# A change to a kernel

A Trainium2 kernel in Tile for eight cores. Each change is traced through the code before it is run; then its result is given, and at the end why.

## The inputs

From the reference program:

~~~python
kernel_name = 'mk_xattn_seq_d2_seqx_r4_fa158f'
~~~

The reference program's inputs, by name, type and shape, before any split over the cores:

~~~text
x: bfloat16 [64, 256, 256]
ctx_1024: bfloat16 [64, 77, 256]
L0_xattn_wq: bfloat16 [256, 1024]
L0_xattn_wk: bfloat16 [256, 1024]
L0_xattn_wv: bfloat16 [256, 1024]
L0_xattn_wo: bfloat16 [1024, 256]
L0_xattn_norm_w: bfloat16 [256]
L1_xattn_mq_w: bfloat16 [16, 256, 16]
L1_xattn_mq_b: bfloat16 [16, 16]
L1_xattn_mk_w: bfloat16 [16, 256, 16]
L1_xattn_mk_b: bfloat16 [16, 16]
L1_xattn_mv_w: bfloat16 [16, 256, 16]
L1_xattn_mv_b: bfloat16 [16, 16]
L1_xattn_m_proj_w: bfloat16 [256, 256]
L1_xattn_m_proj_b: bfloat16 [256]
L1_xattn_cq_w: bfloat16 [16, 256, 16]
L1_xattn_cq_b: bfloat16 [16, 16]
L1_xattn_ck_w: bfloat16 [16, 256, 16]
L1_xattn_ck_b: bfloat16 [16, 16]
L1_xattn_cv_w: bfloat16 [16, 256, 16]
L1_xattn_cv_b: bfloat16 [16, 16]
L1_xattn_c_proj_w: bfloat16 [256, 256]
L1_xattn_c_proj_b: bfloat16 [256]
L1_xattn_f_w1: bfloat16 [256, 1024]
L1_xattn_f_b1: bfloat16 [1024]
L1_xattn_f_w2: bfloat16 [1024, 256]
L1_xattn_f_b2: bfloat16 [256]
L1_xattn_ln1_g: bfloat16 [256]
L1_xattn_ln1_b: bfloat16 [256]
L1_xattn_ln2_g: bfloat16 [256]
L1_xattn_ln2_b: bfloat16 [256]
L1_xattn_ln3_g: bfloat16 [256]
L1_xattn_ln3_b: bfloat16 [256]
~~~

## The kernel

This version passes the check below.

~~~python
from contextlib import ExitStack
from concourse import mybir
import concourse.bass as bass
BF = mybir.dt.bfloat16
F32 = mybir.dt.float32
A = mybir.AluOpType
AF = mybir.ActivationFunctionType
AX = mybir.AxisListType
NEG = -1.0e30
NB = 8
SHIFT = 64.0
SAFE = 1.0e30
REST = (4, 7, 11, 20, 28, 40)
ORDER = (
    "0000101111022000012200210101100021100011001110311110222231220331400221344402223001422110223312031125"
    "0342550551002410441401000225311332513024214303411413502330332144423144044105513600246360122031204711"
    "2331505222153516000403120111123451234425536774535445567275275223665624332643257747343233542222645366"
    "2345674355674473746767776546667377467374533463576347634544663455333345673456677545544446777645665766"
    "5765767666577576557657775656757655556756676667767666676777777777"
)
def input_shard_spec():
    c = ("core_a", "core_b", "hbm")
    return {"x": (c, None, None), "ctx_1024": (c, None, None)}
def kernel(tc, ins, outs):
    nc = tc.nc
    out = outs[0]
    x_in, ctx_in = ins["x"], ins["ctx_1024"]
    L0 = lambda n: ins["L0_xattn_" + n]
    L1 = lambda n: ins["L1_xattn_" + n]
    with ExitStack() as outer:
        cp = outer.enter_context(tc.sbuf_pool(name="const", bufs=1))
        inner = ExitStack()
        psc = inner.enter_context(tc.psum_pool(name="sc", bufs=2))
        pmm = inner.enter_context(tc.psum_pool(name="mm", bufs=4))
        wp = inner.enter_context(tc.sbuf_pool(name="work", bufs=2))
        def mm_tile(dtype=F32):
            return pmm.tile([128, 512 if dtype == F32 else 1024], dtype, name="mm", tag="mm")
        def evac(eng, dst, src, bias=None, scale=None, relu=False):
            if eng == "v":
                if scale is not None and bias is not None:
                    nc.vector.tensor_scalar(dst, src, scale, bias, op0=A.mult, op1=A.add)
                elif scale is not None:
                    nc.vector.tensor_scalar(dst, src, scale, None, op0=A.mult)
                elif bias is not None and relu:
                    nc.vector.tensor_scalar(dst, src, bias, 0.0, op0=A.add, op1=A.max)
                elif bias is not None:
                    nc.vector.tensor_scalar(dst, src, bias, None, op0=A.add)
                else:
                    nc.vector.tensor_copy(dst, src)
            else:
                kw = {}
                if scale is not None:
                    kw["scale"] = scale
                if bias is not None:
                    kw["bias"] = bias
                func = AF.Relu if relu else (AF.Identity if kw else AF.Copy)
                nc.scalar.activation(dst, src, func, **kw)
        K = {}
        wp_p = [3]
        aw = {}
        voff = {}
        SC = lambda: psc.tile([128, 2, 512], F32, name="sc", tag="sc")
        def load_w(eng, ap, kt, n, name):
            t = cp.tile([128, kt, n], BF, name=name)
            eng.dma_start(out=t[:], in_=ap.rearrange("(p k) n -> p k n" if kt == 2 else "(k p) n -> p k n", p=128))
            return t
        def load_hw(eng, ap, name):
            t = cp.tile([128, 16, 2, 16], BF, name=name) if name[-1] == "v" else wp.tile([128, 16, 2, 16], BF, name=name, tag="qu", bufs=7)
            eng.dma_start(out=t[:].rearrange("p h k d -> p h (k d)"), in_=ap.rearrange("h (p k) d -> p h (k d)", k=2))
            return t
        def load_pw(eng, ap, name):
            t = cp.tile([128, 2, 256], BF, name=name)
            eng.dma_start(out=t[:], in_=ap.rearrange("(k p) n -> p k n", p=128))
            return t
        def vgroup(pre, i):
            fl = lambda k: (f"{pre}{k}b", L1(f"{pre}{k}_b").rearrange("h d -> (h d)"), 2)
            return [(f"g{i}", L1(f"ln{i}_g"), 2), (f"b{i}", L1(f"ln{i}_b"), 2), fl("q"), fl("k"), fl("v")]
        vecs = [("nw", L0("norm_w"), 2)] + vgroup("m", 1) + vgroup("c", 2)
        vecs += [("g3", L1("ln3_g"), 2), ("b3", L1("ln3_b"), 2), ("fb1", L1("f_b1"), 8)]
        nvec = sum(n for _, _, n in vecs)
        vec_bf = cp.tile([128, nvec], BF, name="vec_bf")
        vec = cp.tile([128, nvec], F32, name="vec")
        off = 0
        for name, ap, n in vecs:
            voff[name] = off
            off += n
        V = lambda name, k: vec[:, voff[name] + k : voff[name] + k + 1]
        def load_vec(eng, i):
            name, ap, n = vecs[i]
            pat = "(p k) -> p k" if name[0] in "gn" or name in ("b1", "b2", "b3") else "(k p) -> p k"
            eng.dma_start(out=vec_bf[:, voff[name] : voff[name] + n], in_=ap.rearrange(pat, p=128))
        x_tiles = {}
        def load_x(b):
            t = wp.tile([128, 2, 256], BF, name="xbf", tag="xbf", bufs=4)
            nc.sync.dma_start(out=t[:], in_=x_in[b].rearrange("(j q) d -> q j d", q=128))
            x_tiles[b] = t
        ident = cp.tile([128, 128], BF, name="ident")
        nc.gpsimd.memset(ident[:], 1.0)
        nc.gpsimd.affine_select(out=ident[:], in_=ident[:], pattern=[[-1, 128]], compare_op=A.is_equal, fill=0.0, base=0, channel_multiplier=1)
        mhalf = cp.tile([128, 4], F32, name="mhalf")
        nc.vector.memset(mhalf[:], -0.5)
        load_x(0)
        load_x(1)
        load_x(2)
        ctx_n = cp.tile([77, 8, 256], BF, name="ctx_n")
        nc.scalar.dma_start(out=ctx_n[:], in_=ctx_in.rearrange("b k d -> k b d"))
        wk = load_w(nc.sync, L0("wk"), 2, 1024, "wk")
        load_vec(nc.scalar, 0)
        wq = load_w(nc.sync, L0("wq"), 2, 1024, "wq")
        wv = load_w(nc.scalar, L0("wv"), 2, 1024, "wv")
        K["wo"] = load_w(nc.sync, L0("wo"), 8, 256, "wo")
        rowb = cp.tile([1, 3, 256], BF, name="rowb")
        for i, pre in enumerate("mc"):
            for k in range(5):
                load_vec(nc.sync, 1 + 5 * i + k)
            for k in "qkv":
                aw[pre + k] = load_hw(nc.sync, L1(pre + k + "_w"), "w_" + pre + k)
            aw[pre + "p"] = load_pw(nc.sync, L1(pre + "_proj_w"), "w_" + pre + "p")
            nc.sync.dma_start(out=rowb[:, i, :], in_=L1(pre + "_proj_b").rearrange("(o n) -> o n", o=1))
        for k in range(11, 14):
            load_vec(nc.sync, k)
        K["f1"] = load_w(nc.sync, L1("f_w1"), 2, 1024, "f1")
        K["f2"] = load_w(nc.sync, L1("f_w2"), 8, 256, "f2")
        nc.sync.dma_start(out=rowb[:, 2, :], in_=L1("f_b2").rearrange("(o n) -> o n", o=1))
        va0 = []
        for i in range(3):
            t = cp.tile([77, 16, 65], BF, name=f"va0{i}")
            nc.vector.memset(t[:, :, 64:65], 1.0)
            va0.append(t)
        ctxT = cp.tile([128, 2, 616], BF, name="ctxT")
        def setup_ctx():
            for k in range(2):
                ps = mm_tile(BF)
                for b in range(8):
                    nc.tensor.transpose(ps[:, b * 128 : b * 128 + 77], ctx_n[:, b, k::2], ident[:77, :77])
                (nc.scalar.copy if k else nc.vector.tensor_copy)(ctxT[:, k, :].rearrange("p (b c) -> p b c", c=77), ps[:].rearrange("p (b c) -> p b c", c=128)[:, :, 0:77])
        def setup_rest():
            for nm, n in (("m", 256), ("c", 77)):
                K["qs_" + nm] = [cp.tile([128, 4, 256], BF, name=f"qs_{nm}{i}") for i in range(3)]
                K["ks_" + nm] = [cp.tile([128, 4, n], BF, name=f"ks_{nm}{i}") for i in range(3)]
            K["va_m"] = [cp.tile([128, 2, 16, 17], BF, name=f"vam{i}") for i in range(3)]
            K["va_c"] = [cp.tile([77, 16, 17], BF, name=f"vac{i}") for i in range(3)]
            for i in range(3):
                nc.vector.memset(K["qs_m"][i][:], 0.0)
                nc.gpsimd.memset(K["ks_m"][i][:], 1.0)
            yield
            ones_row = cp.tile([1, 128], BF, name="ones_row")
            nc.gpsimd.memset(ones_row[:], 1.0)
            K["brow"] = brow = cp.tile([128, 3, 256], F32, name="brow")
            mkS = cp.tile([128, 4, 128], BF, name="mkS")
            mkN = cp.tile([16, 128], BF, name="mkN")
            i32r = cp.tile([128, 32], BF, name="i32r")
            i16r = cp.tile([16, 16, 16], BF, name="i16r")
            bmask = cp.tile([128, 8, 16], BF, name="bmask")
            K["mkS"], K["mkN"], K["i32r"], K["i16r"], K["bmask"] = mkS, mkN, i32r, i16r, bmask
            nc.vector.memset(mkS[:], 0.0)
            nc.vector.memset(mkN[:], 0.0)
            for t in (i32r, i16r, bmask):
                nc.vector.memset(t[:], 1.0)
            nc.gpsimd.affine_select(out=mkN[:], in_=mkN[:], pattern=[[1, 128]], compare_op=A.is_ge, fill=NEG, base=0, channel_multiplier=-1)
            nc.gpsimd.affine_select(out=i16r[:], in_=i16r[:], pattern=[[0, 16], [-1, 16]], compare_op=A.is_equal, fill=0.0, base=0, channel_multiplier=1)
            nc.gpsimd.affine_select(out=bmask[:], in_=bmask[:], pattern=[[-16, 8], [0, 16]], compare_op=A.is_ge, fill=0.0, base=0, channel_multiplier=1)
            nc.gpsimd.affine_select(out=bmask[:], in_=bmask[:], pattern=[[16, 8], [0, 16]], compare_op=A.is_ge, fill=0.0, base=15, channel_multiplier=-1)
            for h in range(4):
                sl = slice(32 * h, 32 * h + 32)
                nc.gpsimd.affine_select(out=mkS[sl], in_=mkS[sl], pattern=[[32, 4], [-1, 128]], compare_op=A.is_ge, fill=NEG, base=0, channel_multiplier=1)
                nc.gpsimd.affine_select(out=i32r[sl], in_=i32r[sl], pattern=[[-1, 32]], compare_op=A.is_equal, fill=0.0, base=0, channel_multiplier=1)
            yield
            for i in range(3):
                nc.vector.memset(K["va_m"][i][:, :, :, 16:17], 1.0)
                nc.vector.memset(K["va_c"][i][:, :, 16:17], 1.0)
                nc.vector.memset(K["qs_c"][i][:], 0.0)
                nc.gpsimd.memset(K["ks_c"][i][:], 1.0)
            yield
            nc.vector.tensor_copy(vec[:, 2:12], vec_bf[:, 2:12])
            bvb = cp.tile([128, 4, 128], BF, name="bvb")
            def pack(pre):
                for k in "qk":
                    w = cp.tile([128, 2, 256], BF, name="pk_" + pre + k)
                    nc.gpsimd.tensor_copy(w[:].rearrange("p k (h d) -> p h k d", d=16), aw[pre + k][:])
                    aw[pre + k] = w
            def row(i):
                if i < 2:
                    for k in range(2):
                        nc.vector.tensor_copy(bvb[:, 2 * i + k, :], V("mc"[i] + "vb", k).to_broadcast([128, 128]))
                ps = mm_tile()
                nc.tensor.matmul(ps[:, 0:256], lhsT=ones_row[:], rhs=rowb[:, i, :], start=True, stop=(i == 2))
                if i < 2:
                    for k in range(2):
                        nc.tensor.matmul(ps[:, 0:256], lhsT=bvb[:, 2 * i + k, :], rhs=aw["mc"[i] + "p"][:, k, :], start=False, stop=(k == 1))
                nc.vector.tensor_copy(brow[:, i, :], ps[:, 0:256])
            pack("m")
            yield
            row(0)
            yield
            pack("c")
            nc.vector.tensor_copy(vec[:, 12:], vec_bf[:, 12:])
            row(1)
            row(2)
            yield
        def transpose_in(xh, gname, bname):
            xT = wp.tile([128, 2, 256], BF, name="xT", tag="xT", bufs=4)
            ps = mm_tile(BF)
            for k in range(2):
                for tt in range(2):
                    nc.tensor.transpose(ps[:, k * 256 + tt * 128 : k * 256 + tt * 128 + 128], xh[:, tt, k::2], ident[:])
            for k in range(2):
                evac("a" if k else "v", xT[:, k, :], ps[:, k * 256 : k * 256 + 256], scale=V(gname, k), bias=None if bname is None else V(bname, k))
            return xT
        def stats(x):
            st = wp.tile([128, 2, 6], F32, name="st", tag="st", bufs=4)
            mv = wp.tile([128, 2, 2], F32, name="mv", tag="mv", bufs=4)
            for tt in range(2):
                nc.vector.bn_stats(st[:, tt, :], x[:, tt, :])
                nc.vector.bn_aggr(mv[:, tt, :], st[:, tt, :])
            return mv
        def rstd_of(v, eps):
            r = wp.tile([128, 2], F32, name="rstd", tag="rstd", bufs=4)
            t = wp.tile([128, 2], F32, name="rstd_a", tag="rstd_a", bufs=4)
            nc.vector.tensor_scalar(t[:], v, eps, None, op0=A.add)
            nc.gpsimd.tensor_tensor(r[:], t[:], mhalf[:, 0:2], op=A.pow)
            return r
        def layer_norm_h(x):
            mv = stats(x)
            r = rstd_of(mv[:, :, 1], 1e-5)
            xh = wp.tile([128, 2, 256], BF, name="xh", tag="xh", bufs=4)
            for tt in range(2):
                nc.vector.tensor_scalar(xh[:, tt, :], x[:, tt, :], mv[:, tt, 0:1], r[:, tt : tt + 1], op0=A.subtract, op1=A.mult)
            return xh
        def spread(src, dsts, n):
            for dst in dsts:
                for t in range(2):
                    nc.sync.dma_start(
                        out=dst[0::2].rearrange("p (m t) c -> p m t c", m=2)[:, :, t, :],
                        in_=src[64 * t : 64 * t + 64, :, :n],
                    )
        def sampled_c(qu, ku, qs, causal):
            kbd = wp.tile([128, 2, 8, 16], BF, name="kbd", tag="kbd", bufs=3)
            nc.gpsimd.tensor_tensor(
                kbd[:], ku[:, :, 0:16].unsqueeze(2).to_broadcast([128, 2, 8, 16]),
                K["bmask"][:].unsqueeze(1).to_broadcast([128, 2, 8, 16]), op=A.mult)
            yield (2, "m", 300, [("v", 600)], 300)
            negm = wp.tile([128, 2, 16], BF, name="negm", tag="negm", bufs=3)
            ps = mm_tile()
            for tt in range(2):
                cz = causal and tt == 0
                if cz:
                    nc.tensor.matmul(ps[:, 0:256], lhsT=K["mkN"][:], rhs=K["i16r"][:].rearrange("p h c -> p (h c)"), start=True, stop=False)
                for m in range(2):
                    o_ = tt * 256 + m * 128
                    nc.tensor.matmul(ps[:, o_ : o_ + 128], lhsT=qu[:, m, tt * 128 : tt * 128 + 128], rhs=kbd[:, m].rearrange("p h c -> p (h c)"), start=not cz, stop=(m == 1 or not cz))
            nc.vector.tensor_reduce(negm[:], ps[:].rearrange("p (t h c) -> p t h c", t=2, c=16), axis=AX.X, op=A.max, negate=True)
            yield (2, "m", 140, [("v", 340)], 3500)
            pt = mm_tile(BF)
            for tt in range(2):
                nc.tensor.transpose(pt[:16, tt * 128 : tt * 128 + 128], negm[:, tt, :], ident[:])
            ct = wp.tile([16, 256], BF, name="ct", tag="ct", bufs=3)
            nc.vector.tensor_scalar(ct[:], pt[:16, :256], -4.0 * SHIFT, None, op0=A.add)
            for s in range(4):
                nc.sync.dma_start(out=qs[1::32, s, :], in_=ct[4 * s : 4 * s + 4, :])
        def proj(oT, w, kt, res, res_dtype, tag):
            y = wp.tile([128, 2, 256], res_dtype, name=tag, tag="y" if tag == "y" else "xr", bufs=3 if tag == "y" else 5)
            ps = mm_tile()
            for t in range(2):
                for k in range(kt):
                    nc.tensor.matmul(ps[:, t * 256 : t * 256 + 256], lhsT=oT[:, k, t * 128 : t * 128 + 128], rhs=w[:, k, :], start=(k == 0), stop=(k == kt - 1))
            nc.vector.tensor_tensor(y[:], ps[:].rearrange("p (t d) -> p t d", t=2), res[:], op=A.add)
            return y
        def add_row(x, i):
            xb = wp.tile([128, 2, 256], F32, name="xb", tag="xb", bufs=4)
            nc.gpsimd.tensor_tensor(xb[:], x[:], K["brow"][:, i, :].unsqueeze(1).to_broadcast([128, 2, 256]), op=A.add)
            return xb
        recs = cp.tile([128, NB, 96], F32, name="recs")
        def norm_out(ps, nh, w, dst, b, c0):
            rec = recs[:, b, c0 : c0 + nh]
            v = ps[:, : nh * (w + 1)].rearrange("p (h c) -> p h c", c=w + 1)
            nc.vector.reciprocal(rec, v[:, :, w])
            nc.vector.tensor_tensor(dst, v[:, :, 0:w], rec.unsqueeze(2).to_broadcast([128, nh, w]), op=A.mult)
        flag_i = cp.tile([1, 1], mybir.dt.int32, name="flag_i")
        crossed = []
        def share_flag():
            lim = cp.tile([128, 2], F32, name="lim")
            flat = recs[:].rearrange("p b c -> p (b c)")
            nc.vector.tensor_reduce(lim[:, 0:1], flat, axis=AX.X, op=A.max)
            nc.vector.tensor_reduce(lim[:, 1:2], flat, axis=AX.X, op=A.min)
            bad = cp.tile([128, 2], F32, name="bad")
            nc.vector.tensor_scalar(bad[:, 0:1], lim[:, 0:1], SAFE, None, op0=A.is_gt)
            nc.vector.tensor_scalar(bad[:, 1:2], lim[:, 1:2], 1.0 / SAFE, None, op0=A.is_lt)
            mine = cp.tile([128, 16], BF, name="mine")
            every = cp.tile([128, 8, 16], BF, name="every")
            nc.vector.tensor_tensor(mine[:], bad[:, 0:1].to_broadcast([128, 16]), bad[:, 1:2].to_broadcast([128, 16]), op=A.add)
            with tc.collective(replica_groups=[list(range(8))], shared_outs=[every[:]], sems=1) as cc:
                (recv,) = cc.sems
                inc = cc.remote_dma_broadcast_einops(every[:], mine[:], remote_sem=recv, repeat="R p f -> S p R f")
                cc.wait_inc(recv, inc, acquire=[every[:]])
            ones_c = cp.tile([128, 1], BF, name="ones_c")
            nc.gpsimd.memset(ones_c[:], 1.0)
            ps = mm_tile()
            nc.tensor.matmul(ps[0:1, 0:128], lhsT=ones_c[:], rhs=every[:].rearrange("p r f -> p (r f)"), start=True, stop=True)
            tot = cp.tile([1, 1], F32, name="tot")
            nc.vector.tensor_reduce(tot[:], ps[0:1, 0:128], axis=AX.X, op=A.add)
            nc.vector.tensor_copy(flag_i[:], tot[:])
        def attn_out_T(o):
            oT = wp.tile([128, 2, 256], BF, name="oT", tag="oT", bufs=3)
            ps = mm_tile(BF)
            for k in range(2):
                for tt in range(2):
                    nc.tensor.transpose(ps[:, k * 256 + tt * 128 : k * 256 + tt * 128 + 128], o[:, tt, k * 128 : k * 128 + 128], ident[:])
            evac("a", oT[:].rearrange("p k c -> p (k c)"), ps[:, :512])
            return oT
        def proj_qk(w, src, n, bname, eng):
            u = wp.tile([128, 2, 256], BF, name="qu", tag="qu", bufs=7)
            ps = mm_tile()
            for m in range(2):
                for k in range(2):
                    nc.tensor.matmul(ps[:, m * 256 : m * 256 + n], lhsT=w[:, k, m * 128 : m * 128 + 128], rhs=src[:, k, :], start=(k == 0), stop=(k == 1))
            for m in range(2):
                evac(eng, u[:, m, :n], ps[:, m * 256 : m * 256 + n], bias=V(bname, m))
            return u
        def batch(b):
            i2 = b % 3
            x0 = x_tiles[b]
            if 3 <= b + 2 < NB:
                load_x(b + 2)
            csl = slice(b * 77, b * 77 + 77)
            yield 0
            yield (1, "", 0, [("v", 1000), ("p", 900), ("v", 420)], 500)
            mv = stats(x0)
            ms = wp.tile([128, 2], F32, name="ms", tag="ms")
            nc.vector.tensor_tensor(ms[:], mv[:, :, 0], mv[:, :, 0], op=A.mult)
            nc.vector.tensor_tensor(ms[:], ms[:], mv[:, :, 1], op=A.add)
            r = rstd_of(ms[:], 1e-6)
            xh = wp.tile([128, 2, 256], BF, name="xh", tag="xh", bufs=4)
            for tt in range(2):
                nc.vector.tensor_scalar(xh[:, tt, :], x0[:, tt, :], r[:, tt : tt + 1], None, op0=A.mult)
            if b == 0:
                setup_ctx()
            kT = wp.tile([128, 8, 77], BF, name="kT", tag="kT")
            for m0, nm in ((0, 6), (6, 2)):
                yield (0, "m", 80 * nm, [("a", 40 + 70 * nm)], 300)
                ps = mm_tile()
                for i in range(nm):
                    m = m0 + i
                    for k in range(2):
                        nc.tensor.matmul(ps[:, i * 77 : i * 77 + 77], lhsT=wk[:, k, m * 128 : m * 128 + 128], rhs=ctxT[:, k, csl], start=(k == 0), stop=(k == 1))
                evac("a", kT[:, m0 : m0 + nm, :].rearrange("p m c -> p (m c)"), ps[:, : nm * 77])
            va = va0[i2]
            for n in range(2):
                yield (0, "m", 530, [("v", 600)], 300)
                ps = mm_tile()
                for k in range(2):
                    nc.tensor.matmul(ps[:77, :], lhsT=ctxT[:, k, csl], rhs=wv[:, k, n * 512 : n * 512 + 512], start=(k == 0), stop=(k == 1))
                evac("v", va[:, n * 8 : n * 8 + 8, 0:64], ps[:77, :].rearrange("p (h d) -> p h d", d=64))
            yield (1, "m", 300, [("v", 320), ("a", 400)], 300)
            if b == 0:
                nc.vector.tensor_copy(vec[:, 0:2], vec_bf[:, 0:2])
            xT = transpose_in(xh, "nw", None)
            qT = wp.tile([128, 8, 256], BF, name="qT", tag="big8", bufs=5)
            for m2 in range(4):
                yield (m2 == 0, "m", 530, [("a", 480 if b >= 0 else 0)], 300)
                ps = mm_tile()
                for mi in range(2):
                    m = 2 * m2 + mi
                    for k in range(2):
                        nc.tensor.matmul(ps[:, mi * 256 : mi * 256 + 256], lhsT=wq[:, k, m * 128 : m * 128 + 128], rhs=xT[:, k, :], start=(k == 0), stop=(k == 1))
                evac("a", qT[:, 2 * m2 : 2 * m2 + 2, :].rearrange("p m c -> p (m c)"), ps[:])
            PT = wp.tile([128, 16, 256], BF, name="PT", tag="P", bufs=3)[:77]
            for g in range(4):
                yield (g == 0, "s", 270, [("a", 910)], 300)
                s = SC()
                for mi in range(2):
                    m = 2 * g + mi
                    for r_ in range(2):
                        sl = slice(64 * r_, 64 * r_ + 64)
                        nc.tensor.matmul(s[:77, r_, mi * 256 : mi * 256 + 256], lhsT=kT[sl, m, :], rhs=qT[sl, m, :], start=True, stop=True)
                nc.scalar.activation(
                    PT[:, 4 * g : 4 * g + 4, :].rearrange("p (m r) c -> p r m c", r=2),
                    s[:77].rearrange("p r (m c) -> p r m c", m=2), AF.Exp)
            oT0 = wp.tile([128, 8, 256], BF, name="oT0", tag="big8", bufs=5)
            for tt in range(2):
                o = wp.tile([128, 16, 64], BF, name="o0", tag="o0")
                for h0, nh in ((0, 6), (6, 5), (11, 5)):
                    yield (tt + h0 == 0, "m", 35 * nh, [("v", 620)], 300)
                    ps = mm_tile()
                    for i in range(nh):
                        nc.tensor.matmul(ps[:, i * 65 : i * 65 + 65], lhsT=PT[:, h0 + i, tt * 128 : tt * 128 + 128], rhs=va[:, h0 + i, :], start=True, stop=True)
                    norm_out(ps, nh, 64, o[:, h0 : h0 + nh, :], b, 16 * tt + h0)
                yield (2, "m", 540, [("a", 910)], 300)
                ps = mm_tile(BF)
                of = o[:].rearrange("p h d -> p (h d)")
                for m in range(8):
                    nc.tensor.transpose(ps[:, m * 128 : m * 128 + 128], of[:, m * 128 : m * 128 + 128], ident[:])
                evac("a", oT0[:, :, tt * 128 : tt * 128 + 128], ps[:].rearrange("p (m c) -> p m c", c=128))
            yield (1, "m", 2100, [("v", 610)], 300)
            x1 = proj(oT0, K["wo"], 8, x0, F32, "x1")
            yield 1
            yield (1, "", 0, [("v", 830), ("p", 800), ("v", 650)], 300)
            xh = layer_norm_h(x1)
            x1b = add_row(x1, 0)
            yield (1, "m", 300, [("v", 320), ("a", 400)], 300)
            xT = transpose_in(xh, "g1", "b1")
            qs, ks = K["qs_m"][i2], K["ks_m"][i2]
            yield (1, "m", 530, [("v", 760)], 300)
            qu = proj_qk(aw["mq"], xT, 256, "mqb", "v")
            spread(qu, [qs], 256)
            yield (0, "m", 530, [("a", 720), ("p", 400)], 300)
            ku = proj_qk(aw["mk"], xT, 256, "mkb", "a")
            spread(ku, [ks], 256)
            yield from sampled_c(qu, ku, qs, True)
            yield (0, "m", 530, [("v", 600)], 300)
            vm = K["va_m"][i2]
            ps = mm_tile()
            for t in range(2):
                for k in range(2):
                    nc.tensor.matmul(ps[:, t * 256 : t * 256 + 256], lhsT=xT[:, k, t * 128 : t * 128 + 128], rhs=aw["mv"][:, :, k, :], start=(k == 0), stop=(k == 1))
            evac("v", vm[:, :, :, 0:16], ps[:].rearrange("p (t h d) -> p t h d", t=2, d=16))
            mkS, i32r = K["mkS"], K["i32r"]
            P0 = wp.tile([128, 16, 384], BF, name="P0", tag="P0", bufs=2)
            for s_ in range(4):
                yield (s_ == 0, "ss", 420, [("a", 1390)], 300)
                ts = [SC(), SC()]
                for kt in range(2):
                    nq = 256 - 128 * kt
                    o0 = 256 * kt
                    for h in range(4):
                        sl = slice(32 * h, 32 * h + 32)
                        nc.tensor.matmul(ts[h // 2][:, h % 2, o0 : o0 + nq], lhsT=ks[sl, s_, kt * 128 : kt * 128 + 128], rhs=qs[sl, s_, kt * 128 : 256], start=True, stop=False)
                    for i in range(4):
                        o_ = o0 + 32 * i
                        for h in range(4):
                            sl = slice(32 * h, 32 * h + 32)
                            nc.tensor.matmul(ts[h // 2][:, h % 2, o_ : o_ + 32], lhsT=mkS[sl, i, :], rhs=i32r[sl, :], start=False, stop=(i == 3))
                for g in range(2):
                    h0 = 4 * s_ + 2 * g
                    nc.scalar.activation(P0[:, h0 : h0 + 2, :], ts[g][:, :, 0:384], AF.Exp, scale=0.25)
            o = wp.tile([128, 2, 256], BF, name="o1", tag="o1", bufs=3)
            for j in range(2):
                yield (j == 0, "m", 400 + 400 * j, [("v", 620)], 300)
                ps = mm_tile()
                for h in range(16):
                    nc.tensor.matmul(ps[:, h * 17 : h * 17 + 17], lhsT=P0[:, h, j * 128 : j * 128 + 128], rhs=vm[:, 0, h, :], start=True, stop=(j == 0))
                    if j:
                        nc.tensor.matmul(ps[:, h * 17 : h * 17 + 17], lhsT=P0[:, h, 256:384], rhs=vm[:, 1, h, :], start=False, stop=True)
                norm_out(ps, 16, 16, o[:, j, :].rearrange("p (h d) -> p h d", d=16), b, 32 + 16 * j)
            yield (1, "m", 300, [("a", 480)], 300)
            oT = attn_out_T(o)
            yield (1, "m", 530, [("v", 610)], 300)
            x2 = proj(oT, aw["mp"], 2, x1b, F32, "x2")
            yield 2
            yield (1, "", 0, [("v", 830), ("p", 800), ("v", 650)], 300)
            xh = layer_norm_h(x2)
            x2b = add_row(x2, 1)
            qs, ks = K["qs_c"][i2], K["ks_c"][i2]
            yield (0, "m", 160, [("v", 320)], 4500)
            ku = proj_qk(aw["ck"], ctxT[:, :, csl], 77, "ckb", "v")
            spread(ku, [ks], 77)
            yield (0, "m", 270, [("v", 330)], 300)
            vc = K["va_c"][i2]
            ps = mm_tile()
            for k in range(2):
                nc.tensor.matmul(ps[:77, 0:256], lhsT=ctxT[:, k, csl], rhs=aw["cv"][:, :, k, :], start=(k == 0), stop=(k == 1))
            evac("v", vc[:, :, 0:16], ps[:77, 0:256].rearrange("p (h d) -> p h d", d=16))
            yield (1, "m", 300, [("v", 320), ("a", 400)], 300)
            xT = transpose_in(xh, "g2", "b2")
            yield (1, "m", 530, [("a", 720), ("p", 400)], 300)
            qu = proj_qk(aw["cq"], xT, 256, "cqb", "a")
            spread(qu, [qs], 256)
            yield from sampled_c(qu, ku, qs, False)
            PC = wp.tile([128, 16, 256], BF, name="PC", tag="P", bufs=3)[:77]
            for s2 in range(2):
                yield (s2 == 0, "ss", 270, [("a", 1810)], 300)
                ts = [SC(), SC()]
                for si in range(2):
                    for h in range(4):
                        sl = slice(32 * h, 32 * h + 32)
                        nc.tensor.matmul(ts[h // 2][:77, h % 2, si * 256 : si * 256 + 256], lhsT=ks[sl, 2 * s2 + si, :], rhs=qs[sl, 2 * s2 + si, :], start=True, stop=True)
                for g in range(2):
                    nc.scalar.activation(
                        PC[:].rearrange("p (s h) c -> p h s c", h=4)[:, 2 * g : 2 * g + 2, 2 * s2 : 2 * s2 + 2, :],
                        ts[g][:77].rearrange("p h (s c) -> p h s c", s=2), AF.Exp, scale=0.25)
            o = wp.tile([128, 2, 256], BF, name="o1", tag="o1", bufs=3)
            for tt in range(2):
                yield (tt == 0, "m", 400, [("v", 620)], 300)
                ps = mm_tile()
                for h in range(16):
                    nc.tensor.matmul(ps[:, h * 17 : h * 17 + 17], lhsT=PC[:, h, tt * 128 : tt * 128 + 128], rhs=vc[:, h, :], start=True, stop=True)
                norm_out(ps, 16, 16, o[:, tt, :].rearrange("p (h d) -> p h d", d=16), b, 64 + 16 * tt)
            yield (1, "m", 300, [("a", 480)], 300)
            oT = attn_out_T(o)
            yield (1, "m", 530, [("v", 610)], 300)
            x3 = proj(oT, aw["cp"], 2, x2b, F32, "x3")
            crossed.append(b)
            yield 3
            yield (1, "", 0, [("v", 830), ("p", 800), ("v", 650)], 300)
            xh = layer_norm_h(x3)
            x3b = add_row(x3, 2)
            if len(crossed) == NB:
                flush(NB - 2)
                share_flag()
                crossed.append(-1)
            yield (1, "m", 300, [("v", 320), ("a", 400)], 300)
            xT = transpose_in(xh, "g3", "b3")
            hT = wp.tile([128, 8, 256], BF, name="hT", tag="big8", bufs=5)
            for m2 in range(4):
                yield (m2 == 0, "m", 530, [("v", 390), ("a", 360)], 300)
                ps = mm_tile()
                for mi in range(2):
                    m = 2 * m2 + mi
                    for k in range(2):
                        nc.tensor.matmul(ps[:, mi * 256 : mi * 256 + 256], lhsT=K["f1"][:, k, m * 128 : m * 128 + 128], rhs=xT[:, k, :], start=(k == 0), stop=(k == 1))
                for mi in range(2):
                    m = 2 * m2 + mi
                    evac("a" if mi else "v", hT[:, m, :], ps[:, mi * 256 : mi * 256 + 256], bias=V("fb1", m), relu=True)
            yield (1, "m", 2100, [("v", 610)], 300)
            y = proj(hT, K["f2"], 8, x3b, BF, "y")
            done[b] = (y, now[0])
        def gather_store(y, b, pre):
            if b >= NB - 2:
                every = wp.tile([128, 8, 2, 256], BF, name="every_y", tag="P", bufs=wp_p[0])
                with tc.collective(replica_groups=[list(range(8))], shared_outs=[every[:]], sems=1) as cc:
                    (recv,) = cc.sems
                    inc = cc.remote_dma_broadcast_einops(
                        every[:].rearrange("p r t d -> p r (t d)"), y[:].rearrange("p t d -> p (t d)"),
                        remote_sem=recv, repeat="R p f -> S p R f")
                    cc.wait_inc(recv, inc, acquire=[every[:]])
                for t in range(2):
                    nc.sync.dma_start(out=out.rearrange("(r b) (t p) d -> b t p r d", r=8, p=128)[b, t], in_=every[:, :, t, :])
                return
            gath = nc.dram_tensor(f"{pre}{b}", [8, 2, 128, 256], BF)
            with tc.collective(replica_groups=[list(range(8))], shared_outs=[gath[:]], sems=1) as cc:
                (recv,) = cc.sems
                inc = cc.remote_dma_broadcast_einops(
                    gath[:].rearrange("r t p d -> r p t d"), y[:],
                    remote_sem=recv, repeat="R p t d -> S R p t d")
                cc.wait_inc(recv, inc, acquire=[gath[:]])
            nc.sync.dma_start(
                out=out.rearrange("(r b) (c q) d -> b r c (q d)", r=8, c=16)[b],
                in_=gath[:].rearrange("r t (c q) d -> r (t c) (q d)", c=8))
        rest = setup_rest()
        streams = {}
        now = [0]
        done = {}
        def flush(last, wait=0):
            for b in sorted(done):
                if b <= last and now[0] - done[b][1] >= wait:
                    gather_store(done.pop(b)[0], b, "gath")
        def advance(b):
            d = next(streams[b], None)
            while isinstance(d, int):
                d = next(streams[b], None)
        for n, c in enumerate(ORDER):
            b = int(c)
            if b not in streams:
                streams[b] = batch(b)
                advance(b)
            now[0] = n
            advance(b)
            flush(NB - 3, 25)
            if n in REST:
                next(rest)
        flush(NB)
        inner.close()
        flag = nc.values_load(flag_i[0:1, 0:1], min_val=0, max_val=128 * 256)
        F = {}
        def robust_setup():
            for nm, n in (("m", 256), ("c", 77)):
                F["k0_" + nm] = wp.tile([128, 4, n], BF, name="k0_" + nm, bufs=1)
                nc.vector.memset(F["k0_" + nm][:], 0.0)
            F["negc0"] = wp.tile([128, 2, 128], BF, name="negc0", bufs=1)
            nc.vector.memset(F["negc0"][:], 0.0)
            F["sel"] = sel = wp.tile([128, 16, 77], BF, name="sel", bufs=1)
            F["mkN"] = mkN = wp.tile([128, 4, 128], BF, name="mkNf", bufs=1)
            nc.vector.memset(sel[:], 1.0)
            nc.vector.memset(mkN[:], 0.0)
            for r in range(2):
                sl = slice(64 * r, 64 * r + 64)
                nc.gpsimd.affine_select(out=sel[sl], in_=sel[sl], pattern=[[-1, 16], [0, 77]], compare_op=A.is_equal, fill=0.0, base=0, channel_multiplier=1)
            for h in range(4):
                sl = slice(32 * h, 32 * h + 32)
                nc.gpsimd.affine_select(out=mkN[sl], in_=mkN[sl], pattern=[[-32, 4], [1, 128]], compare_op=A.is_ge, fill=NEG, base=0, channel_multiplier=-1)
        def put_c(negc, qs):
            ps = mm_tile(BF)
            for tt in range(2):
                nc.tensor.transpose(ps[:16, tt * 128 : tt * 128 + 128], negc[:, tt, :], ident[:])
            ct = wp.tile([16, 256], BF, name="ct", tag="ct", bufs=3)
            nc.vector.tensor_copy(ct[:], ps[:16, :256])
            for s in range(4):
                nc.sync.dma_start(out=qs[1::32, s, :], in_=ct[4 * s : 4 * s + 4, :])
        def robust(b):
            i2 = 0
            load_x(b)
            x0 = x_tiles[b]
            csl = slice(b * 77, b * 77 + 77)
            mv = stats(x0)
            ms = wp.tile([128, 2], F32, name="ms", tag="ms")
            nc.vector.tensor_tensor(ms[:], mv[:, :, 0], mv[:, :, 0], op=A.mult)
            nc.vector.tensor_tensor(ms[:], ms[:], mv[:, :, 1], op=A.add)
            r = rstd_of(ms[:], 1e-6)
            xh = wp.tile([128, 2, 256], BF, name="xh", tag="xh", bufs=4)
            for tt in range(2):
                nc.vector.tensor_scalar(xh[:, tt, :], x0[:, tt, :], r[:, tt : tt + 1], None, op0=A.mult)
            kT = wp.tile([128, 8, 77], BF, name="kT", tag="kT")
            for m0, nm in ((0, 6), (6, 2)):
                ps = mm_tile()
                for i in range(nm):
                    m = m0 + i
                    for k in range(2):
                        nc.tensor.matmul(ps[:, i * 77 : i * 77 + 77], lhsT=wk[:, k, m * 128 : m * 128 + 128], rhs=ctxT[:, k, csl], start=(k == 0), stop=(k == 1))
                evac("a", kT[:, m0 : m0 + nm, :].rearrange("p m c -> p (m c)"), ps[:, : nm * 77])
            va = va0[i2]
            for n in range(2):
                ps = mm_tile()
                for k in range(2):
                    nc.tensor.matmul(ps[:77, :], lhsT=ctxT[:, k, csl], rhs=wv[:, k, n * 512 : n * 512 + 512], start=(k == 0), stop=(k == 1))
                evac("v", va[:, n * 8 : n * 8 + 8, 0:64], ps[:77, :].rearrange("p (h d) -> p h d", d=64))
            xT = transpose_in(xh, "nw", None)
            qT = wp.tile([128, 8, 256], BF, name="qT", tag="big8", bufs=3)
            for m2 in range(4):
                ps = mm_tile()
                for mi in range(2):
                    m = 2 * m2 + mi
                    for k in range(2):
                        nc.tensor.matmul(ps[:, mi * 256 : mi * 256 + 256], lhsT=wq[:, k, m * 128 : m * 128 + 128], rhs=xT[:, k, :], start=(k == 0), stop=(k == 1))
                evac("a", qT[:, 2 * m2 : 2 * m2 + 2, :].rearrange("p m c -> p (m c)"), ps[:])
            negc = F["negc0"]
            for tt in range(2):
                for half in range(2):
                    s = SC()
                    for mi in range(4):
                        m = half * 4 + mi
                        for r_ in range(2):
                            sl = slice(64 * r_, 64 * r_ + 64)
                            nc.tensor.matmul(s[:, r_, mi * 77 : mi * 77 + 77], lhsT=qT[sl, m, tt * 128 : tt * 128 + 128], rhs=kT[sl, m, :], start=True, stop=True)
                    nc.vector.tensor_reduce(
                        negc[:, tt, half * 8 : half * 8 + 8].rearrange("p (m r) -> p r m", r=2),
                        s[:, :, 0:308].rearrange("p r (m c) -> p r m c", c=77),
                        axis=AX.X, op=A.max, negate=True)
            nc.vector.tensor_copy(negc[:, :, 64:80], negc[:, :, 0:16])
            cT = wp.tile([128, 256], BF, name="cT", tag="cT")
            ps = mm_tile(BF)
            for tt in range(2):
                nc.tensor.transpose(ps[:, tt * 128 : tt * 128 + 128], negc[:, tt, :], ident[:])
            evac("v", cT[:], ps[:, :256])
            PT = wp.tile([128, 16, 256], BF, name="PT", tag="P", bufs=2)[:77]
            for g in range(4):
                s = SC()
                for mi in range(2):
                    m = 2 * g + mi
                    for r_ in range(2):
                        sl = slice(64 * r_, 64 * r_ + 64)
                        nc.tensor.matmul(s[:77, r_, mi * 256 : mi * 256 + 256], lhsT=F["sel"][sl, 2 * m + r_, :], rhs=cT[sl, :], start=True, stop=False)
                    for r_ in range(2):
                        sl = slice(64 * r_, 64 * r_ + 64)
                        nc.tensor.matmul(s[:77, r_, mi * 256 : mi * 256 + 256], lhsT=kT[sl, m, :], rhs=qT[sl, m, :], start=False, stop=True)
                nc.scalar.activation(
                    PT[:, 4 * g : 4 * g + 4, :].rearrange("p (m r) c -> p r m c", r=2),
                    s[:77].rearrange("p r (m c) -> p r m c", m=2), AF.Exp)
            oT0 = wp.tile([128, 8, 256], BF, name="oT0", tag="big8", bufs=3)
            for tt in range(2):
                o = wp.tile([128, 16, 64], BF, name="o0", tag="o0")
                for h0, nh in ((0, 6), (6, 5), (11, 5)):
                    ps = mm_tile()
                    for i in range(nh):
                        nc.tensor.matmul(ps[:, i * 65 : i * 65 + 65], lhsT=PT[:, h0 + i, tt * 128 : tt * 128 + 128], rhs=va[:, h0 + i, :], start=True, stop=True)
                    norm_out(ps, nh, 64, o[:, h0 : h0 + nh, :], b, 16 * tt + h0)
                ps = mm_tile(BF)
                of = o[:].rearrange("p h d -> p (h d)")
                for m in range(8):
                    nc.tensor.transpose(ps[:, m * 128 : m * 128 + 128], of[:, m * 128 : m * 128 + 128], ident[:])
                evac("a", oT0[:, :, tt * 128 : tt * 128 + 128], ps[:].rearrange("p (m c) -> p m c", c=128))
            x1 = proj(oT0, K["wo"], 8, x0, F32, "x1")
            xh = layer_norm_h(x1)
            x1b = add_row(x1, 0)
            xT = transpose_in(xh, "g1", "b1")
            qs, ks, k0 = K["qs_m"][i2], K["ks_m"][i2], F["k0_m"]
            spread(proj_qk(aw["mq"], xT, 256, "mqb", "a"), [qs], 256)
            spread(proj_qk(aw["mk"], xT, 256, "mkb", "a"), [k0, ks], 256)
            vm = K["va_m"][i2]
            ps = mm_tile()
            for t in range(2):
                for k in range(2):
                    nc.tensor.matmul(ps[:, t * 256 : t * 256 + 256], lhsT=xT[:, k, t * 128 : t * 128 + 128], rhs=aw["mv"][:, :, k, :], start=(k == 0), stop=(k == 1))
            evac("v", vm[:, :, :, 0:16], ps[:].rearrange("p (t h d) -> p t h d", t=2, d=16))
            mkN, mkS, i32r = F["mkN"], K["mkS"], K["i32r"]
            n3 = wp.tile([128, 16, 3], F32, name="n3", tag="n3")
            for s_ in range(4):
                ts = [SC(), SC()]
                for j in range(2):
                    nk = 128 + 128 * j
                    o0 = 128 * j
                    for h in range(4):
                        sl = slice(32 * h, 32 * h + 32)
                        nc.tensor.matmul(ts[h // 2][:, h % 2, o0 : o0 + nk], lhsT=qs[sl, s_, j * 128 : j * 128 + 128], rhs=k0[sl, s_, 0:nk], start=True, stop=False)
                    for i in range(4):
                        o_ = 256 * j + 32 * i
                        for h in range(4):
                            sl = slice(32 * h, 32 * h + 32)
                            nc.tensor.matmul(ts[h // 2][:, h % 2, o_ : o_ + 32], lhsT=mkN[sl, i, :], rhs=i32r[sl, :], start=False, stop=(i == 3))
                for g in range(2):
                    h0 = 4 * s_ + 2 * g
                    nc.vector.tensor_reduce(n3[:, h0 : h0 + 2, :], ts[g][:, :, 0:384].rearrange("p h (b c) -> p h b c", b=3), axis=AX.X, op=A.max, negate=True)
            negm = wp.tile([128, 2, 16], BF, name="negm", tag="negm")
            nc.vector.tensor_copy(negm[:, 0, :], n3[:, :, 0])
            nc.vector.tensor_tensor(negm[:, 1, :], n3[:, :, 1], n3[:, :, 2], op=A.min)
            put_c(negm, qs)
            P0 = wp.tile([128, 16, 384], BF, name="P0", tag="P0", bufs=2)
            for s_ in range(4):
                ts = [SC(), SC()]
                for kt in range(2):
                    nq = 256 - 128 * kt
                    o0 = 256 * kt
                    for h in range(4):
                        sl = slice(32 * h, 32 * h + 32)
                        nc.tensor.matmul(ts[h // 2][:, h % 2, o0 : o0 + nq], lhsT=ks[sl, s_, kt * 128 : kt * 128 + 128], rhs=qs[sl, s_, kt * 128 : 256], start=True, stop=False)
                    for i in range(4):
                        o_ = o0 + 32 * i
                        for h in range(4):
                            sl = slice(32 * h, 32 * h + 32)
                            nc.tensor.matmul(ts[h // 2][:, h % 2, o_ : o_ + 32], lhsT=mkS[sl, i, :], rhs=i32r[sl, :], start=False, stop=(i == 3))
                for g in range(2):
                    h0 = 4 * s_ + 2 * g
                    nc.scalar.activation(P0[:, h0 : h0 + 2, :], ts[g][:, :, 0:384], AF.Exp, scale=0.25)
            o = wp.tile([128, 2, 256], BF, name="o1", tag="o1", bufs=3)
            for j in range(2):
                ps = mm_tile()
                for h in range(16):
                    nc.tensor.matmul(ps[:, h * 17 : h * 17 + 17], lhsT=P0[:, h, j * 128 : j * 128 + 128], rhs=vm[:, 0, h, :], start=True, stop=(j == 0))
                    if j:
                        nc.tensor.matmul(ps[:, h * 17 : h * 17 + 17], lhsT=P0[:, h, 256:384], rhs=vm[:, 1, h, :], start=False, stop=True)
                norm_out(ps, 16, 16, o[:, j, :].rearrange("p (h d) -> p h d", d=16), b, 32 + 16 * j)
            oT = attn_out_T(o)
            x2 = proj(oT, aw["mp"], 2, x1b, F32, "x2")
            xh = layer_norm_h(x2)
            x2b = add_row(x2, 1)
            qs, ks, k0 = K["qs_c"][i2], K["ks_c"][i2], F["k0_c"]
            spread(proj_qk(aw["ck"], ctxT[:, :, csl], 77, "ckb", "v"), [k0, ks], 77)
            vc = K["va_c"][i2]
            ps = mm_tile()
            for k in range(2):
                nc.tensor.matmul(ps[:77, 0:256], lhsT=ctxT[:, k, csl], rhs=aw["cv"][:, :, k, :], start=(k == 0), stop=(k == 1))
            evac("v", vc[:, :, 0:16], ps[:77, 0:256].rearrange("p (h d) -> p h d", d=16))
            xT = transpose_in(xh, "g2", "b2")
            spread(proj_qk(aw["cq"], xT, 256, "cqb", "a"), [qs], 256)
            negm = wp.tile([128, 2, 16], BF, name="negm", tag="negm")
            for s2 in range(2):
                ts = [SC(), SC()]
                for si in range(2):
                    for tt in range(2):
                        o_ = (2 * si + tt) * 77
                        for h in range(4):
                            sl = slice(32 * h, 32 * h + 32)
                            nc.tensor.matmul(ts[h // 2][:, h % 2, o_ : o_ + 77], lhsT=qs[sl, 2 * s2 + si, tt * 128 : tt * 128 + 128], rhs=k0[sl, 2 * s2 + si, :], start=True, stop=True)
                for g in range(2):
                    nc.vector.tensor_reduce(
                        negm[:].rearrange("p t (s h) -> p h s t", h=4)[:, 2 * g : 2 * g + 2, 2 * s2 : 2 * s2 + 2, :],
                        ts[g][:, :, 0:308].rearrange("p h (s t c) -> p h s t c", s=2, t=2),
                        axis=AX.X, op=A.max, negate=True)
            put_c(negm, qs)
            PC = wp.tile([128, 16, 256], BF, name="PC", tag="P", bufs=2)[:77]
            for s2 in range(2):
                ts = [SC(), SC()]
                for si in range(2):
                    for h in range(4):
                        sl = slice(32 * h, 32 * h + 32)
                        nc.tensor.matmul(ts[h // 2][:77, h % 2, si * 256 : si * 256 + 256], lhsT=ks[sl, 2 * s2 + si, :], rhs=qs[sl, 2 * s2 + si, :], start=True, stop=True)
                for g in range(2):
                    nc.scalar.activation(
                        PC[:].rearrange("p (s h) c -> p h s c", h=4)[:, 2 * g : 2 * g + 2, 2 * s2 : 2 * s2 + 2, :],
                        ts[g][:77].rearrange("p h (s c) -> p h s c", s=2), AF.Exp, scale=0.25)
            o = wp.tile([128, 2, 256], BF, name="o1", tag="o1", bufs=3)
            for tt in range(2):
                ps = mm_tile()
                for h in range(16):
                    nc.tensor.matmul(ps[:, h * 17 : h * 17 + 17], lhsT=PC[:, h, tt * 128 : tt * 128 + 128], rhs=vc[:, h, :], start=True, stop=True)
                norm_out(ps, 16, 16, o[:, tt, :].rearrange("p (h d) -> p h d", d=16), b, 64 + 16 * tt)
            oT = attn_out_T(o)
            x3 = proj(oT, aw["cp"], 2, x2b, F32, "x3")
            xh = layer_norm_h(x3)
            x3b = add_row(x3, 2)
            xT = transpose_in(xh, "g3", "b3")
            hT = wp.tile([128, 8, 256], BF, name="hT", tag="big8", bufs=3)
            for m2 in range(4):
                ps = mm_tile()
                for mi in range(2):
                    m = 2 * m2 + mi
                    for k in range(2):
                        nc.tensor.matmul(ps[:, mi * 256 : mi * 256 + 256], lhsT=K["f1"][:, k, m * 128 : m * 128 + 128], rhs=xT[:, k, :], start=(k == 0), stop=(k == 1))
                for mi in range(2):
                    m = 2 * m2 + mi
                    evac("a", hT[:, m, :], ps[:, mi * 256 : mi * 256 + 256], bias=V("fb1", m), relu=True)
            y = proj(hT, K["f2"], 8, x3b, BF, "y")
            gather_store(y, b, "again")
        with tc.If(flag > 0):
            with (
                tc.psum_pool(name="sc_f", bufs=2) as psc,
                tc.psum_pool(name="mm_f", bufs=4) as pmm,
                tc.sbuf_pool(name="work_f", bufs=2) as wp,
            ):
                wp_p[0] = 2
                robust_setup()
                for b in range(NB):
                    robust(b)
~~~

## The check

Each version is built for the chip and then run in the instruction-level simulator with its race detector on. The run must end, and the outputs must be finite and agree with the reference within bounds. A version can fail by a data race, a semaphore race, a deadlock, NaN or inf, wrong values, a read of memory that it has not written, or a refusal by the build. The simulator fills memory that was never written with NaN and refuses most reads of bytes that still belong to an earlier tile. Tile gives a tile its slot at its first write; tiles of one tag take their slots in the order in which the code first writes them, while other ready work may be reordered; a deadlock over slots is found when the kernel is built.

## Change 1, to the kernel above

~~~diff
--- before.py
+++ after.py
@@ -12,11 +12,11 @@
 SAFE = 1.0e30
 REST = (4, 7, 11, 20, 28, 40)
 ORDER = (
-    "0000101111022000012200210101100021100011001110311110222231220331400221344402223001422110223312031125"
-    "0342550551002410441401000225311332513024214303411413502330332144423144044105513600246360122031204711"
-    "2331505222153516000403120111123451234425536774535445567275275223665624332643257747343233542222645366"
-    "2345674355674473746767776546667377467374533463576347634544663455333345673456677545544446777645665766"
-    "5765767666577576557657775656757655556756676667767666676777777777"
+    "0000120011112221002000000111112000111000001112032211112303312202214344400103222410022223311003120113"
+    "4255505521124004140413032200031314542004514223335111102244433332011304444550136124660031012243025073"
+    "3551120561222130000143221031111543125354467723455556274472537656642256423377457232432656333644652222"
+    "3274353475566677744437757666634477773657463345734643567344663554647335333456677555464744465567746766"
+    "7575676666755776655757776556775656755557666667767667666777777777"
 )
 def input_shard_spec():
     c = ("core_a", "core_b", "hbm")
~~~

### Trace

1. The single hunk replaces the five ORDER strings. No instruction, operand, shape, tag or buffer count changes. What moves is the order in which the eight `batch(b)` generators emit code. That touches the rotating tags (`xr`, `xb`, `P`, `P0`, `big8`, `y`, `qu`, `xbf`), the hand-rotated `va0`, `qs_*`, `ks_*`, `va_*` indexed by `b % 3`, and the moments of `next(rest)` and `flush`.

2. Steps per batch. `advance` skips integer yields and stops at tuples. Tuples number 23 up to the x1 projection, 38 up to x2, 51 up to x3 and 58 up to y. Creation reaches tuple 1, so 58 further advances are needed to reach `done[b] = ...`. Eight batches need 464, and the string has 4*100+64 = 464 characters.

3. Does each digit occur 58 times? By lines 1 to 4: 0 has 33+19+6 = 58; 1 has 30+17+11 = 58; 2 has 22+15+20+1 = 58; 3 has 10+16+15+17 = 58. Digit 4 tallies 5+18+14+22 = 59, one over. A surplus advance is harmless because of `next(streams[b], None)`. With a fixed length, though, it would leave one of 5, 6, 7 one short and its y unmade. Four exact totals suggest a slip in this hand tally of close-packed digits, but the point stays open.

4. Is setup emitted before use? REST fires after n = 4, 7, 11, 20, 28, 40. Batch 0's segment 24, `add_row(x1, 0)`, falls at n=56, while `row(0)` is emitted at 28. Segment 26 needs `pack("m")`, emitted at 20. `pack("c")`, `row(1)` and `row(2)` at 40 precede every segment 39. Batch 0's segment 6 at n=7 writes `vec[:, 0:2]`; batch 1 has had only one advance by then. `setup_ctx` runs in batch 0's first segment.

5. Does a new batch overwrite a `b % 3` buffer too early? `va0`: batch 3's fourth segment is at n=58, when batch 0 has finished 24 segments, past the last read at 21. Batch 4's is at n=70, with batch 1 at 23. Batch 5's comes at n=106, with batch 2 at 23 since n=101. Batches 6 (n=208) and 7 (n=253) find 3 and 4 past 26. `qs_m`: batch 3's segment 26 is at n=199, with batch 0 at 52; the later pairs are at least as wide apart. Program order therefore keeps old reads ahead of new writes, and Tile tracks those.

6. `x_tiles`: first appearances are 0, 1, 2, 3, 4, 5, 6, 7 at n=0, 4, 5, 46, 66, 102, 178, 197. Each load of b+2 is emitted before batch b+2 is created.

7. Can `P0` (2 slots) deadlock? A third tenant would hold `sc` tiles that an earlier tenant still needs. Segments 31 to 36 run: batch 0 at 91–114, 1 at 109–132, 2 at 154–191, 3 at 233–273, 4 at 261–292, 5 at 323–362, 6 from 389, 7 from 397. Never more than two overlap.

8. `P` (3 slots): PT of 3 spans 121–162, PT of 4 133–172, PC of 0 168–185, PC of 1 187–204, PT of 5 from 196. At most two are live there.

9. `xb` (4 slots) is held from segment 24 to 58. At n=220 batch 4 asks for a fifth while batch 0 releases only at 225. Does anything in between depend on it? Steps 221–224 are 3, 2, 2, 1 at segments 29, 42, 43, 53; none allocates `xb` or reads batch 4's x1b. At 355 batch 3's x3b waits for batch 4's segment 51 at 363; batch 3's segments 53 to 55 use `xh`, and its reader, segment 58, is at 372. Both waits resolve.

10. `y` (3 slots): batches 0 and 1 end at 225 and 234, 2 at 301, 3 at 372. `flush(NB - 3, 25)` frees the first ones long before the tail, where only 5, 6 and 7 need hold slots. Weights in `qu` leave after n=20 and n=40, before segment 26 of batch 0.

11. `share_flag` still runs once, when `len(crossed) == NB`, after every `norm_out`; appending -1 prevents a second run.

12. Weighing: no hazard or slot cycle was found. The riskiest new access is the early fifth `xb` at n=220, closed by batch 0's `proj(hT, K["f2"], 8, x3b, BF, "y")` at 225. The remaining doubt is the tally in step 3, which if real would leave one batch's output rows unwritten. The likelier outcome is a legal reschedule that passes.

Verdict before the run: it passes the check (chance of passing: 66 in 100).

### Result

The version passed the check.

## Why change 1 passed

A near version read memory that it had not written, or went out of bounds:

~~~text
concourse.bass_interp.WorkerFailure: Worker process crashed during simulation: 1 (exit code 1), 2 (exit code 1), 4 (exit code 1), 5 (exit code 1), 6 (exit code 1), 7 (exit code 1), 8 (exit code 1)
Worker 1 raised RuntimeError: Attempt to read data for sbuf tensor ctxT_173 (id: 32) accessed memory that's uninitialized
(The other workers' errors are in this exception's `raised`, and on stderr.)
~~~

From that version to this one:

~~~diff
--- before.py
+++ after.py
@@ -13,9 +13,9 @@
 REST = (4, 7, 11, 20, 28, 40)
 ORDER = (
-    "1111100000222220100000000111120003333311110000222201110111104444412222010015555503222100222233331140"
-    "0001211221111333324444000220000444411205555512233310111022224446666603333131004444314100555511302243"
-    "0207777733112041222130000555133210111124123333442455556224454444666675225777723352326666325533344222"
-    "2324533455666777744435555777666633477774647643373446367366744554645456633333377555474444666657747777"
-    "5566566666557776557657776556775667555557666667767766666777777777"
+    "0000120011112221002000000111112000111000001112032211112303312202214344400103222410022223311003120113"
+    "4255505521124004140413032200031314542004514223335111102244433332011304444550136124660031012243025073"
+    "3551120561222130000143221031111543125354467723455556274472537656642256423377457232432656333644652222"
+    "3274353475566677744437757666634477773657463345734643567344663554647335333456677555464744465567746766"
+    "7575676666755776655757776556775656755557666667767667666777777777"
 )
 def input_shard_spec():
~~~

`ctxT` has one writer, `if b == 0: setup_ctx()`, in the first traced segment of batch 0. Every batch reads it one segment later through `rhs=ctxT[:, k, csl]`. Nothing in `batch(b)` checks that batch 0 has begun, so only `ORDER` puts the write ahead of the reads in program order.

Here `ORDER` starts "000012". Batch 0's segment 1, with `setup_ctx()`, is emitted at n=0. Batch 1 starts at n=4, batch 2 at n=5. Tile then orders each read after a write it has already seen.

The near version starts "1111100000". Batch 1 emits segment 1 at n=0 without `setup_ctx()`, and at n=1 its kT matmul reads `ctxT`. Batch 0 first appears at n=5. Its message names `ctxT_173` as uninitialized. Tile tracks accesses as they are traced, so a write emitted later is no producer for an earlier read.

The other work done only for b == 0, the copy into `vec[:, 0:2]`, is also in time: batch 0's segment 6 is at n=7, when batch 1 has emitted one segment.

Each digit occurs 58 times, exactly the segments of a batch, so every `y` is made. The rotating tags also resolve: the fifth `xb` request at n=220 waits for batch 0's last reader at n=225.

On a chip. No chip run of this version is shown, and a pass in the simulator leaves that open.

The trace in hindsight. The forecast was right. Step 4's "`setup_ctx` runs in batch 0's first segment", with step 6's first appearances, decided it, though step 12 named `xb` as the riskiest access.

Step 3 is false: "5+18+14+22 = 59"; the third string holds 13 fours, so 58. The open doubt is void.

Step 6: "46 ... 197" should be 47 for batch 3 and 198 for batch 7.

Step 7: batch 4's "261–292" is 265–293, and batch 6's "from 389" is from 383. At most two still overlap.

Step 9: "segment 51 at 363" is 365. Before it batch 3 emits only segment 53, at 360; 54 and 55 come at 367 and 368, and they read `xT`, not `xh`. Nor is one `xb` slot "held from segment 24 to 58": a batch's three `xb` tiles have their last readers at segments 38, 51 and 58, which is why batch 4's segment 51 frees a slot.

The pass settles the slot doubts for the build and simulator.

To carry over. When an emission-order table for interleaved generators changes, find the setup that only one generator emits and check that its segment comes before the first read by any other; then count each generator's entries against its segments.
